# A change to a kernel

A Trainium2 kernel in raw Bass. Each change is traced through the code before it is run; then its result is given, and at the end why.

## The inputs

The reference program's inputs, by name, type and shape:

~~~text
L0_attn_x: float32 [2, 1024, 128]
L0_attn_Wq: float32 [128, 128]
L0_attn_Wk: float32 [128, 128]
L0_attn_Wv: float32 [128, 128]
L0_attn_Wo: float32 [128, 128]
L0_attn_Wd: float32 [1, 128]
L0_attn_bd: float32 [1]
L0_attn_out_scale: float32 [1]
L0_ffn_routers: float32 [4, 128, 16]
L0_ffn_W1: float32 [16, 128, 512]
L0_ffn_W2: float32 [16, 512, 128]
L1_attn_W_ctrl: float32 [128, 864]
L1_attn_b_ctrl: float32 [864]
L1_attn_W_block: float32 [64, 2, 2]
L1_attn_qconv_w: float32 [128, 4]
L1_attn_kconv_w: float32 [128, 4]
L1_attn_vconv_w: float32 [128, 4]
L1_attn_rms_m_w: float32 [8]
L1_attn_rms_v_w: float32 [128]
L1_attn_W_out: float32 [256, 128]
L1_attn_b_out: float32 [128]
L1_ffn_router_w: float32 [8, 128]
L1_ffn_router_b: float32 [8]
L1_ffn_expert_w: float32 [8, 128, 128]
L1_ffn_expert_b: float32 [8, 128]
~~~

## The kernel

This version passes the check below. Parts that the changes do not touch are left out, as marked.

~~~python
import math
import concourse.bass as bass
from concourse import mybir
from contextlib import ExitStack
F32 = mybir.dt.float32
BF16 = mybir.dt.bfloat16
I32 = mybir.dt.int32
ALU = mybir.AluOpType
ACT = mybir.ActivationFunctionType
AX_X = mybir.AxisListType.X
def build(nc, ins, out):
    x_in = ins["L0_attn_x"]
    B, S, D = x_in.shape
    P = 128
    N = B * S
    NT = N // P
    TB = S // P
    routers, W1, W2 = ins["L0_ffn_routers"], ins["L0_ffn_W1"], ins["L0_ffn_W2"]
    L, _, E = routers.shape
    FF = W1.shape[2]
# ... lines 21 to 23 left out
    G = 4
    NG = NT // G
# ... lines 26 to 28 left out
    E1 = ins["L1_ffn_expert_w"].shape[0]
    HD = ins["L1_attn_rms_m_w"].shape[0]
    H = D // HD
# ... lines 32 to 34 left out
    OFF = [sum(sizes[:n]) for n in range(len(sizes) + 1)]
    C = N // P
    NC = S // C
    CG = 8
# ... lines 39 to 46 stand in the diff
    y_dram = nc.dram_tensor("results", [N + NS * P, D], F32, kind="Internal")
    with ExitStack() as ctx:
        def sb(name, shape, dt=F32):
            return ctx.enter_context(nc.sbuf_tensor(name, shape, dt))
        def sem(name):
            return ctx.enter_context(nc.semaphore(name))
        PS = ctx.enter_context(nc.psum_tensor("PS", [P, 8, 512], F32))
        W1s = sb("W1s", [P, E * FF])
        W2s = sb("W2s", [P, E * FC * D])
        xres = sb("xres", [P, NT, D])
        xrow = sb("xrow", [P, NT, XW])
        xcur = xrow[:, :, 0:D]
        xT = sb("xT", [P, N])
# ... lines 60 to 62 left out
        kT = sb("kT", [P, N])
# ... lines 64 to 67 left out
        ident = sb("ident", [P, P])
# ... lines 69 to 72 left out
        after = sb("after", [P, P])
# ... lines 74 to 117 left out
        ewT = sb("ewT", [P, E1 * D])
# ... lines 119 to 123 left out
        plane_tmp = sb("plane_tmp", [P, S])
# ... lines 125 to 129 left out
        wblk = sb("wblk", [P, 4])
        nwblk = sb("nwblk", [P, 4])
# ... lines 132 to 140 left out
        perm = sb("perm", [P, P])
        seqmean = sb("seqmean", [P, B])
        eps_col = sb("eps_col", [P, 1])
        eps_kq = sb("eps_kq", [P, 1])
# ... lines 145 to 147 left out
        nstd = selbuf[:, :].rearrange("p (n m) -> p n m", n=2)
# ... lines 149 to 153 left out
        y0 = sb("y0", [P, VC + 1, 2])
        lg1 = tcmpbuf[:, :].rearrange("p (n t e) -> p n t e", n=4, e=E1)
        sel = selbuf[:, :].rearrange("p (t e) -> p t e", t=NT)
        rev1 = rev[:, E - E1:E]
        U = 2 * S
        u = [W1s[:, n * U:(n + 1) * U] for n in range(4)] + [W2s[:, n * U:(n + 1) * U] for n in range(4)]
        pre = W1s[:, 0:3 * B * (K - 1 + S)].rearrange("p (n b t) -> p n b t", n=3, b=B)
        post = [u[4], u[5], u[6]]
        sqb = u[7]
# ... lines 163 to 168 stand in the diff
        Qc = kT[:, :].rearrange("p (t h i) -> p t h i", t=C, h=H)
        Vc = vtok[:, :, :].rearrange("p t (h i) -> p t h i", h=H)
        bKc = wdec[:, :, :].rearrange("p b (t h i) -> p (b t) h i", h=H, i=HD)
        xcur_f = xrow[:, :, :].rearrange("p t d -> p (t d)")[:, 0:N]
        X = [v.rearrange("p (c h i) -> p c h i", h=H, i=HD) for v in (xcur_f, u[0])]
        tmp = u[1].rearrange("p (c h i) -> p c h i", h=H, i=HD)
        aX = u[2].rearrange("p (c h i) -> p c h i", h=H, i=HD)
        qX = [v.rearrange("p (c h i) -> p c h i", h=H, i=HD) for v in (u[3], u[7])]
# ... lines 177 to 183 stand in the diff
        BDS = W1s[:, 2 * U:4 * U].rearrange("p (n b c m) -> p n b c m", n=2, b=B, c=CG)
        gate = u[5].rearrange("p (t d) -> p t d", d=D)
        vproj = u[6].rearrange("p (t d) -> p t d", d=D)
        vT = zneg
        vsq = slotbuf[:, 0:U].rearrange("p (r t) -> p r t", r=2)
        vstd, vinv = mx[:, :].rearrange("p (b t) -> p b t", b=B), first
        scaled = u[6].rearrange("p (n e o) -> p n e o", n=2, e=E1)
# ... lines 191 to 255 left out
        pa_mm = sem("pa_mm")
        pa_ev = sem("pa_ev")
        pd_mm = sem("pd_mm")
# ... lines 259 to 261 left out
        conv_done = sem("conv_done")
        post_ready = sem("post_ready")
        ang_red = sem("ang_red")
# ... lines 265 to 271 stand in the diff
        sel_ready = sem("sel_ready")
        x_new = sem("x_new")
        ax_ready = sem("ax_ready")
        r_ready = sem("r_ready")
        rT_mm = sem("rT_mm")
        rT_ev = sem("rT_ev")
        trans_mm = sem("trans_mm")
        trans_ev = sem("trans_ev")
# ... lines 280 to 285 left out
        y1_mm = sem("y1_mm")
        y1_ev = sem("y1_ev")
        ysum_mm = sem("ysum_mm")
        ysum_ev = sem("ysum_ev")
        o_ready = sem("o_ready")
        planes_ready = sem("planes_ready")
        vec_done = sem("vec_done")
        y0_ready = sem("y0_ready")
        v_ready = [sem(f"v_ready{r}") for r in range(2)]
# ... lines 295 to 301 left out
        gate_ev = sem("gate_ev")
        eb_mm = sem("eb_mm")
        eb_ev = sem("eb_ev")
# ... lines 305 to 318 left out
        TWO_PI = 2 * math.pi
        TWO_PI_HI = 6.28125
        TWO_PI_LO = TWO_PI - TWO_PI_HI
        PI_DOWN = 3.1415925
        ROUND = 1.5 * 2 ** 23
# ... lines 324 to 330 left out
        def _(sp):
            for g in range(NG):
                sp.dma_start(xres[:, g * G:(g + 1) * G, :], x_tiles[:, g * G:(g + 1) * G, :]).then_inc(ld_x[g], 16)
# ... lines 334 to 342 left out
            sp.dma_start(W1s[:, :].rearrange("d (e f) -> d e f", e=E), W1.rearrange("e d f -> d e f")).then_inc(ld_w1, 16)
# ... lines 344 to 347 left out
            def load(dst, src):
                sp.dma_start(dst, src).then_inc(ld_l1, 16)
# ... lines 350 to 354 left out
            for n, w in enumerate("kqv"):
                load(taps[:, n, :], ins[f"L1_attn_{w}conv_w"][:, :])
                part = OFF[{"q": 3, "k": 4, "v": 5}[w]]
# ... lines 358 to 372 left out
            for l in range(L):
                def load_tile(i, c):
# ... lines 375 to 379 left out
                    src = xs_tiles[l][:, bass.ds(k, 1), :].rearrange("p t d -> p (t d)") if not isinstance(k, int) \
                        else xs_tiles[l][:, k, :]
                    sp.dma_start(xring[:, r, :], src).then_inc(ld_tile[r], 16)
# ... lines 383 to 390 left out
                for g in range(NG):
                    tt = slice(g * G, (g + 1) * G)
                    sp.dma_start(xcur[:, tt, :], y_tiles[:, tt, :]).then_inc(ld_tok[g], 16)
            sp.wait_ge(pads, 1)
            for t in range(G):
                sp.dma_start(ebias[32 * t:32 * t + E1, t, :], ins["L1_ffn_expert_b"][:, :]).then_inc(ld_ebias, 16)
            out_tiles = out.rearrange("b (t p) d -> p (b t) d", p=P)
            for n, g in enumerate(ORDER):
                sp.wait_ge(x3_ready, n + 1)
                sp.dma_start(out_tiles[:, g * G:(g + 1) * G, :], xres[:, g * G:(g + 1) * G, :]).then_inc(st_out, 16)
            sp.wait_ge(st_out, 16 * NG)
        @block.gpsimd
        def _(pool):
            seq = [0]
            def step(ins_):
                seq[0] += 1
                ins_.then_inc(pool_seq, 1)
                pool.wait_ge(pool_seq, seq[0])
# ... lines 409 to 482 left out
            M4 = mpl.rearrange("p r i (c t) -> p r i c t", t=VL)
            Z3 = zneg.rearrange("p r (c t) -> p r c t", t=VL)
            def vec_step(t):
                for r in range(2):
                    seq[0] += 1
                    pool.tensor_tensor(vprod[:, r, :, :, :], M4[:, r, :, :, t].unsqueeze(2).to_broadcast([P, 2, 2, VC]),
                                       M4[:, :, :, :, t - 1], ALU.mult).then_inc(pool_seq, 1)
                step(pool.tensor_tensor(yprod[:, :, :, :], M4[:, :, :, :, t],
                                        Z3[:, :, :, t - 1].unsqueeze(1).to_broadcast([P, 2, 2, VC]), ALU.mult))
                seq[0] += 1
                pool.tensor_tensor(M4[:, :, :, :, t], vprod[:, :, 0, :, :], vprod[:, :, 1, :, :],
                                   ALU.add).then_inc(pool_seq, 1)
                step(pool.tensor_tensor(ysum[:, :, :], yprod[:, :, 0, :], yprod[:, :, 1, :], ALU.add))
                o = pool.tensor_tensor(Z3[:, :, :, t], ysum[:, :, :], Z3[:, :, :, t], ALU.subtract)
                if t < VL - 1:
# ... lines 498 to 525 stand in the diff
                pool.wait_ge(x_new, t + 1)
                if t >= 2:
                    pool.wait_ge(rT_mm, t - 1)
                pool.tensor_tensor(qX[t % 2], X[(t + 1) % 2], Qc[:, t, :, :].unsqueeze(1).to_broadcast([P, 2 * HD, H, HD]),
                                   ALU.mult).then_inc(r_ready, 1)
                if t == 0:
                    step(pool.tensor_scalar(swt[:, :, :], swt[:, :, :], 1.0, None, ALU.subtract))
                elif t == 1:
                    pool.tensor_tensor(zneg, zneg, swt[:, :, :], ALU.mult).then_inc(planes_ready, 1)
                    pool.wait_ge(planes_ready, 1)
                    step(pool.tensor_scalar(Z3[:, :, :, 0], Z3[:, :, :, 0], -1.0, None, ALU.mult))
# ... lines 537 to 548 stand in the diff
                    pool.wait_ge(corr_mm, B * CG * (g - 1))
                for b in range(B):
                    pool.wait_ge(s_ready[b], CG * (g + 1) - 1)
                    c0 = b * NC + g * CG
                    pool.tensor_tensor(BDS[:, g % 2, b, :, :].rearrange("p c (j h) -> p (c j) h", h=H),
# ... lines 554 to 569 stand in the diff
            def step(ins_):
                seq[0] += 1
                ins_.then_inc(dve_seq, 1)
                dve.wait_ge(dve_seq, seq[0])
            def norm_mean(n, g):
                tt = slice(g * G, (g + 1) * G)
# ... lines 576 to 583 left out
                dve.tensor_tensor(xcur[:, tt, :], xres[:, tt, :], stat[:, 0, tt].unsqueeze(2).to_broadcast([P, G, D]),
                                  ALU.subtract).then_inc(centred, 1)
            def norm_var(n, g):
                tt = slice(g * G, (g + 1) * G)
# ... lines 588 to 590 left out
                dve.tensor_scalar(stat[:, 1, tt], stat[:, 1, tt], 1.0 / D, 1e-5, ALU.mult, ALU.add).then_inc(ln_var, 1)
            def norm_scale(n, g):
                tt = slice(g * G, (g + 1) * G)
# ... lines 594 to 609 left out
            def route(l):
# ... lines 611 to 613 left out
                if l == 0:
                    dve.tensor_scalar(ldec[:, 0, :], lg[:, :, E], bd[:, 0:1], None, ALU.add).then_inc(dec_eps, 1)
                step(dve.tensor_reduce(mx[:, :], lg[:, :, 0:E], AX_X, ALU.max))
                dve.tensor_tensor(sh[:, :, :], lg[:, :, 0:E], mx[:, :].unsqueeze(2).to_broadcast([P, NT, E]),
                                  ALU.subtract).then_inc(shifted, 1)
# ... lines 619 to 647 left out
            def attention(b):
# ... lines 649 to 666 left out
                for g in range(TB // G):
                    dve.wait_ge(proj_mm, b * (TB // G) + g + 1)
                    tt = slice(b * TB + g * G, b * TB + (g + 1) * G)
                    dve.scalar_tensor_tensor(out=xres[:, tt, :], in0=PS[:, 6 + g, :].rearrange("p (t d) -> p t d", t=G),
                                             scalar=oscale[:, 0:1], in1=xres[:, tt, :],
                                             op0=ALU.mult, op1=ALU.add).then_inc(attn_added, 1)
            def prepare():
                dve.wait_ge(ld_l1, LD_L1)
                dve.wait_ge(consts1, 1)
                for n in range(2):
                    dve.wait_ge(pd_mm, n + 1)
                    dve.tensor_copy(ewT[:, n * 512:(n + 1) * 512], PS[:, 6 + n, :]).then_inc(pd_ev, 1)
                dve.tensor_copy(wmrow16[:, :, :], wmrow[:, :].unsqueeze(2).to_broadcast([1, HD, H])).then_inc(diag_ready, 1)
# ... lines 680 to 682 left out
                dve.wait_ge(pd_mm, 3)
# ... lines 684 to 686 left out
            def tile_dve(l, i, c):
                k = i * R + c
                at = l * NS
                if c < NS:
# ... lines 691 to 693 left out
                    dve.tensor_copy(w1st[:, c % 2, :], W1s[:, bass.ds(w, FF)]).then_inc(w1_staged, 1)
# ... lines 695 to 706 left out
            for l in range(L):
# ... lines 708 to 711 left out
                if l == 0:
                    dve.wait_ge(dec_sig, 1)
                    dve.tensor_scalar(ldec[:, 1, :], ldec[:, 1, :], 1e-8, None, ALU.add).then_inc(dec_eps, 1)
# ... lines 715 to 728 left out
            job = [3]
            def bank():
                dve.wait_ge(pd_mm, job[0] + 1)
                job[0] += 1
                return PS[:, 6 + (job[0] - 1) % 2, :]
            def conv(n):
                dve.wait_ge(pa_ev, CTRL_EV[n])
                dve.wait_ge(pads, 1)
                o = post[n].rearrange("p (b t) -> p b t", b=B)
                step(dve.tensor_scalar(o, pre[:, n, :, 0:S], taps[:, n, 0:1], None, ALU.mult))
                for j in range(1, K):
                    c = dve.scalar_tensor_tensor(out=o, in0=pre[:, n, :, j:j + S], scalar=taps[:, n, j:j + 1], in1=o,
                                                 op0=ALU.mult, op1=ALU.add)
                    if j < K - 1:
                        step(c)
# ... lines 744 to 764 stand in the diff
            dve.wait_ge(pd_ev, job[0])
            step(dve.tensor_reduce(mx[:, :], lg1[:, 0, :, :], AX_X, ALU.max))
            dve.tensor_tensor(lg1[:, 1, :, :], lg1[:, 0, :, :], mx[:, :].unsqueeze(2).to_broadcast([P, NT, E1]),
                              ALU.subtract).then_inc(sh1, 1)
            dve.wait_ge(sh1, 1)
            step(dve.scalar_tensor_tensor(out=lg1[:, 3, :, :], in0=lg1[:, 1, :, :], scalar=0.0,
                                          in1=rev1.unsqueeze(1).to_broadcast([P, NT, E1]),
# ... lines 772 to 784 left out
            dve.wait_ge(pa_ev, PA_ALL)
            def expert_sum(g):
                tt = slice(g * G, (g + 1) * G)
                dve.wait_ge(ysum_mm, (g + 1) * G)
                dve.tensor_tensor(xres[:, tt, :], xres[:, tt, :], PS[:, 6 + g % 2, :].rearrange("p (t d) -> p t d", t=G),
                                  ALU.add).then_inc(ysum_ev, 1)
            for t in range(C):
# ... lines 792 to 796 left out
                step(dve.tensor_tensor(tmp, pred[:, :, :].unsqueeze(3).to_broadcast([P, 2 * HD, H, HD]),
                                       bKc[:, t, :, :].unsqueeze(1).to_broadcast([P, 2 * HD, H, HD]), ALU.mult))
                if t >= G + 2 and t % G == 2:
                    expert_sum(t // G - 1)
                dve.wait_ge(ax_ready, t + 1)
                if t >= 2:
                    dve.wait_ge(r_ready, t - 1)
                dve.tensor_tensor(xn, aX, tmp, ALU.subtract).then_inc(x_new, 1)
# ... lines 805 to 816 stand in the diff
                                  PT[:, :, b * NC:b * NC + CG].rearrange("p i c -> p c i").unsqueeze(3).to_broadcast([P, CG, HD, H]),
                                  headof[:, :].unsqueeze(1).unsqueeze(1).to_broadcast([P, CG, HD, H]),
# ... lines 819 to 827 stand in the diff
                                             in1=y0[:, c + 1, :], op0=ALU.mult, op1=ALU.add)
                if c < VC - 1:
                    step(o)
                else:
                    o.then_inc(y0_ready, 1)
                    dve.wait_ge(y0_ready, 1)
            def vec_final(n):
                t4 = sinp.rearrange("p (c t) -> p c t", t=VL)
                if n % 2 == 0:
                    step(dve.tensor_tensor(t4, M4[:, 1, n // 2, :, :],
                                           y0[:, 0:VC, n // 2].unsqueeze(2).to_broadcast([P, VC, VL]), ALU.mult))
                elif n == 1:
                    step(dve.tensor_tensor(Z3[:, 1, :, :], Z3[:, 1, :, :], t4, ALU.add))
                else:
                    dve.tensor_tensor(Z3[:, 1, :, :], Z3[:, 1, :, :], t4, ALU.add).then_inc(v_ready[1], 1)
            dve.wait_ge(trans_ev, 6)
# ... lines 844 to 846 left out
            for c in range(1, NC - 1):
                for b in range(B):
# ... lines 849 to 858 stand in the diff
            g = NC // CG - 1
            dve.wait_ge(corr_mm, B * CG * (g - 1))
            for b in range(B):
                dve.wait_ge(s_ready[b], NC - 1)
                c0 = b * NC + g * CG
                dve.tensor_tensor(BDS[:, g % 2, b, :, :].rearrange("p c (j h) -> p (c j) h", h=H),
                                  Sall[:, c0:c0 + CG, :].rearrange("p c j -> p (c j)").unsqueeze(2).to_broadcast([P, CG * HD, H]),
                                  headof[:, :].unsqueeze(1).to_broadcast([P, CG * HD, H]),
                                  ALU.mult).then_inc(bds_last, 1)
            def reads(n):
                half = ORDER[n]
                dve.wait_ge(corr_mm, B * (NC // 2 if half % 2 == 0 else NC))
                src = PS[:, half, :].rearrange("p (c t) -> p c t", t=C)
                cc = slice(half * (P // NG), (half + 1) * (P // NG))
                dve.tensor_tensor(oT[:, half * 512:(half + 1) * 512].rearrange("p (c t) -> p c t", t=C), src,
                                  olocT[:, :, cc].rearrange("p t c -> p c t"), ALU.add).then_inc(o_ready, 1)
# ... lines 875 to 886 left out
            def result(n):
                half = ORDER[n]
                tt = slice(half * G, (half + 1) * G)
                dve.wait_ge(out_mm, n + 1)
                dve.wait_ge(vp_ev, NG)
                dve.wait_ge(gate_ev, NG)
# ... lines 893 to 895 left out
                dve.tensor_tensor(xres[:, tt, :], xres[:, tt, :], xcur[:, tt, :], ALU.add).then_inc(x3_ready, 1)
# ... lines 897 to 913 left out
        def _(act):
            def layernorm(n):
                for g in range(NG + 1):
# ... lines 917 to 920 left out
                    if g:
                        tt = slice((g - 1) * G, g * G)
                        act.wait_ge(ln_var, n * NG + g)
                        act.activation(stat[:, 2, tt], stat[:, 1, tt], ACT.Sqrt).then_inc(ln_std, 1)
            layernorm(0)
            def tokens_T(l):
                for g in range(NG):
                    act.wait_ge(xt_tr, l * NG + g + 1)
                    act.activation(xT[:, g * 512:(g + 1) * 512], PS[:, g % 2, :], ACT.Copy).then_inc(xt_ready, 1)
            def qkv():
                for n in range(3 * NG):
# ... lines 932 to 938 left out
                    act.activation(dst, bank, ACT.Copy).then_inc(qkv_ready, 1)
            def attention(b):
                for j in reversed(range(TB)):
# ... lines 942 to 945 left out
                    act.activation(wdec[:, n % 2, 0:w], dist[:, S - w:S], ACT.Exp,
                                   scale=ldec[:, 2, b * TB + j:b * TB + j + 1]).then_inc(decay_w, 1)
                act.wait_ge(ret_mm, (b + 1) * TB)
                for h in range(S // 512):
                    if b:
                        act.wait_ge(proj_mm, b * (TB // G))
                    act.activation(retT[:, h * 512:(h + 1) * 512], PS[:, 4 + h, :], ACT.Copy).then_inc(ret_ev, 1)
            def tile_act(l, i, c):
# ... lines 954 to 960 left out
                if c >= 2:
# ... lines 962 to 966 left out
                    act.activation(yring[:, r, :], PS[:, 4 + c % 2, 0:D], ACT.Copy,
                                   scale=slot_w[:, r:r + 1]).then_inc(y_ev, 1)
            for l in range(L):
# ... lines 970 to 972 left out
                if l == 0:
                    act.wait_ge(dec_eps, 1)
                    act.activation(ldec[:, 1, :], ldec[:, 0, :], ACT.Sigmoid).then_inc(dec_sig, 1)
# ... lines 976 to 990 left out
            job = [0]
            def evac(dst, func, **more):
                act.wait_ge(pa_mm, job[0] + 1)
                act.activation(dst, PS[:, 2 + job[0] % 4, :], func, **more).then_inc(pa_ev, 1)
                job[0] += 1
            def plane(n, dst, func):
                for h in range(S // 512):
                    evac(dst[:, h * 512:(h + 1) * 512], func, bias=pbias[:, n:n + 1])
            def ctrl(n):
                for b in range(B):
                    for h in range(S // 512):
                        a = K - 1 + h * 512
                        evac(pre[:, n, b, a:a + 512], ACT.Identity, bias=cbias[:, n:n + 1])
            def silu(n):
                act.wait_ge(conv_done, n + 1)
                act.activation(post[n], post[n], ACT.Silu).then_inc(post_ready, 1)
                act.wait_ge(post_ready, n + 1)
            def square(n):
# ... lines 1009 to 1051 stand in the diff
            act.wait_ge(sh1, 1)
            act.activation(lg1[:, 2, :, :], lg1[:, 1, :, :], ACT.Exp).then_inc(ex1, 1)
            act.wait_ge(ab_ready, 1)
            evac(selT, ACT.Copy)
            act.wait_ge(conv_done, 3)
            def reads_evac(g):
# ... lines 1058 to 1060 left out
                tt = slice(g * G, (g + 1) * G)
                act.activation(qeffT[:, tt, :].rearrange("p t c -> p (t c)"), PS[:, g % 2, :], ACT.Copy).then_inc(rT_ev, 1)
                act.activation(olocT[:, tt, :].rearrange("p t c -> p (t c)"), PS[:, 2 + g % 2, :], ACT.Copy).then_inc(rT_ev, 1)
            act.wait_ge(ab_ready, 1)
            act.wait_ge(xstate0, 1)
            def expert_scale(t):
                if t >= 2:
                    act.wait_ge(ysum_mm, t - 1)
                act.wait_ge(y1_mm, t + 1)
                act.wait_ge(sel_ready, 1)
                for e in range(E1):
                    o = act.activation(scaled[:, t % 2, e, :], PS[:, 4 + e // 4, e % 4 * D:(e % 4 + 1) * D], ACT.Copy,
                                       scale=sel[:, t, e:e + 1])
                o.then_inc(y1_ev, 1)
            for t in range(C):
                if t:
                    act.wait_ge(x_new, t)
                for h in range(H):
                    o = act.activation(aX[:, :, h, :], X[t % 2][:, :, h, :],
                                       ACT.Copy, scale=ab[:, t, h:h + 1])
                o.then_inc(ax_ready, 1)
                if t % G == 1 and t > G:
                    reads_evac(t // G - 1)
                if 2 <= t < 2 + NG:
                    g = t - 2
# ... lines 1086 to 1094 stand in the diff
            for n in range(2):
                trans_evac(n, PT[:, 4 * n:4 * n + 4, :].rearrange("p i c -> p (i c)"))
            for n in range(2):
                trans_evac(2 + n, QT0[:, n * 512:(n + 1) * 512])
# ... lines 1099 to 1101 left out
            act.wait_ge(trans_ev, 6)
# ... lines 1103 to 1111 left out
            for g in range(1, NC // CG):
# ... lines 1113 to 1119 left out
                if g == 4:
                    for r in range(2):
                        act.wait_ge(v_ready[r], 1)
                        act.wait_ge(v_ready[1 - r], 1)
                        act.activation(vsq[:, r, :], vT[:, r, :], ACT.Square).then_inc(vsq_ready, 1)
                if g == 5:
                    act.wait_ge(vms_mm, 1)
                    act.activation(vstd[:, :], PS[:, 1, 0:NT].rearrange("p (t b) -> p b t", b=B), ACT.Sqrt,
                                   bias=eps_col[:, 0:1]).then_inc(vstd_ready, 1)
# ... lines 1129 to 1136 left out
            def roots(n):
                half = ORDER[n]
                act.wait_ge(oms_mm, n + 1)
                act.activation(ostd[:, half * G * H:(half + 1) * G * H], PS[:, 4 + n % 2, 0:G * H], ACT.Sqrt,
                               bias=eps_col[:, 0:1]).then_inc(ostd_ready, 1)
            def spread(n):
                half = ORDER[n]
                act.wait_ge(oinv_ready, n + 1)
                act.activation(oinvx[:, half * 512:(half + 1) * 512].rearrange("p (t j h) -> p t j h", j=HD, h=H),
                               oinv[:, half * G * H:(half + 1) * G * H].rearrange("p (t h) -> p t h", h=H)
                               .unsqueeze(2).to_broadcast([P, G, HD, H]), ACT.Copy).then_inc(oinvx_ready, 1)
# ... lines 1148 to 1160 left out
        def _(pe):
# ... lines 1162 to 1205 left out
            def attention(b):
# ... lines 1207 to 1235 left out
                for g in range(TB // G):
                    pe.wait_ge(ret_ev, b * (S // 512) + g + 1)
# ... lines 1238 to 1241 left out
            def prepare():
                pe.wait_ge(ld_l1, LD_L1)
                pe.wait_ge(pos_ready, B + 1)
                for n in range(2):
                    for e in range(4):
                        m = pe.transpose(PS[:, 6 + n, e * D:(e + 1) * D], ew_raw[:, n * 4 + e, :], ident[:, :])
                    m.then_inc(pd_mm, 1)
                pe.wait_ge(diag_ready, 1)
                pe.wait_ge(pd_ev, 1)
                pe.matmul(PS[:, 6, 0:1], wmrow16[0:1, :, :].rearrange("p i h -> p (i h)"), ident[0:1, 0:1],
                          start=True, stop=True).then_inc(pd_mm, 1)
                pe.wait_ge(pd_ev, 3)
            def tile_mm(l, i, c):
                k = i * R + c
                at = l * NS
                if c < NS:
                    pe.wait_ge(ld_tile[c % R], passed(l, i, c) * 16)
                    pe.transpose(PS[:, c % 2, 0:P], xring[:, c % R, 0:D], ident[:, :]).then_inc(x_tr, 1)
# ... lines 1260 to 1306 left out
            def abank():
                n = aj[0]
                aj[0] += 1
                if n >= 4:
                    pe.wait_ge(pa_ev, n - 3)
                return PS[:, 2 + n % 4, :]
            def dbank():
# ... lines 1314 to 1317 left out
            def plane(first_col, stride):
                for h in range(S // 512):
                    o = abank()
                    for b in range(B):
                        m = pe.matmul(o[b * 64:(b + 1) * 64, :], wc[:, first_col:first_col + 63 * stride + 1:stride],
                                      xT[:, b * S + h * 512:b * S + (h + 1) * 512], start=True, stop=True)
                    m.then_inc(pa_mm, 1)
            def ctrl(part):
                for g in range(NG):
                    pe.matmul(abank(), wc[:, OFF[part]:OFF[part + 1]], xT[:, g * 512:(g + 1) * 512],
                              start=True, stop=True).then_inc(pa_mm, 1)
            def by_step(v, t):
                return v.rearrange("p (c t) -> p t c", t=C)[:, t, :]
            def sumsq(n):
                o = abank()
                pe.wait_ge(sq_ready, n + 1)
                for t in range(C):
                    m = pe.matmul(o[:, t * H:(t + 1) * H], by_step(sqb, t), headsel[:, :], start=True, stop=True)
                m.then_inc(pa_mm, 1)
            def chunks(v, bank, done):
                for g in range(NG):
                    o = bank()
# ... lines 1340 to 1348 stand in the diff
            for t in range(C):
# ... lines 1350 to 1360 stand in the diff
                m = pe.matmul(o[:, t * E1:(t + 1) * E1], xT[:, t * P:(t + 1) * P], rw1[:, :], start=True, stop=True)
            m.then_inc(pd_mm, 1)
            pe.wait_ge(post_ready, 3)
            chunks(post[2], abank, pa_mm)
            o = abank()
            pe.wait_ge(sel_ready, 1)
            for g in range(NG):
                m = pe.transpose(o[:, g * P:(g + 1) * P], sel[:, g * G:(g + 1) * G, :].rearrange("p t e -> p (t e)"),
                                 ident[:, :])
# ... lines 1370 to 1375 stand in the diff
                if n == 0 and g >= 2:
                    pe.wait_ge(ysum_ev, g - 1)
                if n == 0 and g == 1:
                    pe.wait_ge(gate_ev, NG)
# ... lines 1380 to 1397 stand in the diff
                    for n in range(G):
                        tt = t * G + n
                        pe.matmul(PS[:, 7, n * D:(n + 1) * D], xT[:, tt * P:(tt + 1) * P], wc[:, OFF[8]:OFF[9]],
                                  start=True, stop=False)
# ... lines 1402 to 1407 stand in the diff
                        m = pe.matmul(PS[:, 2 * n + g % 2, (t % G) * P:(t % G + 1) * P],
# ... lines 1409 to 1427 stand in the diff
                    pe.wait_ge(rT_ev, 2 * (NG - 1))
                if g >= 2:
                    pe.wait_ge(eb_ev, g - 1)
                pe.matmul(PS[:, 2 * (g % 2), :], selT[:, g * P:(g + 1) * P], ebias.rearrange("p t o -> p (t o)"),
                          start=True, stop=True).then_inc(eb_mm, 1)
            def correct(b, c):
                g = c // CG
                if c == 0 and b == 0:
                    pe.wait_ge(rT_ev, 2 * NG)
                    pe.wait_ge(eb_ev, NG)
# ... lines 1438 to 1454 left out
            def vec_proj(n):
# ... lines 1456 to 1460 left out
                half = slice(b * 64, (b + 1) * 64)
                for t in range(G):
                    tb = ORDER[n] % 2 * G + t
                    for r in range(2):
# ... lines 1465 to 1478 stand in the diff
                    pe.wait_ge(bd_first, B)
                elif c % CG == 0:
                    pe.wait_ge(bd_ready, c // CG)
                for b in range(B):
                    pe.wait_ge(s_ready[b], c)
                    pe.matmul(PS[:, 4 + b, 0:HD], BD[:, (c // CG) % 2, b, c % CG, :], Sall[:, b * NC + c, :],
# ... lines 1485 to 1490 stand in the diff
                    vec_proj(c - VINV)
                if VINV + 5 <= c < VINV + 7:
                    vec_proj(c - VINV - 3)
# ... lines 1494 to 1498 left out
            def mean_squares(n):
# ... lines 1500 to 1503 left out
                for t in range(G):
                    tt = half * G + t
# ... lines 1506 to 1508 left out
            def turn(n):
# ... lines 1510 to 1513 left out
                for t in range(G):
                    tt = half * G + t
                    m = pe.transpose(PS[:, 6 + n % 2, t * P:(t + 1) * P], oinvx[:, tt * P:(tt + 1) * P], ident[:, :])
                m.then_inc(oinv_tr, 1)
            def project(n):
                half = ORDER[n]
                pe.wait_ge(m_ready, n + 1)
                for t in range(G):
                    tt = half * G + t
# ... lines 1523 to 1563 left out
~~~

## The check

Each version is built for the chip and then run in the instruction-level simulator with its race detector on. The run must end, and the outputs must be finite and agree with the reference within bounds. A version can fail by a data race, a semaphore race, a deadlock, NaN or inf, wrong values, a read of memory that it has not written, or a refusal by the build. The simulator fills memory that was never written with NaN and refuses most reads of bytes that still belong to an earlier tile. The race detector takes semaphore waits and drains, with what follows from them, as order. Queue order serves between TensorE's matmuls and transposes, except in the row-tile case below; on another engine it does not order a compute instruction's write after an earlier compute instruction's read, whatever the distance. It also counts as data races, when nothing orders them, two engines on one PSUM bank and 32-partition quadrant, reads included; two matmuls from different row tiles of one tiling mode into one bank and quadrant; and two Pool instructions in which different Q7 cores both read or both write the same 16 partitions, the cores being counted from each operand's start partition. A wait on an engine's compute instruction covers its earlier compute instructions. Most reads of SBUF or PSUM bytes last written under another tensor's name are refused, padding included.

## Change 1, to the kernel above

~~~diff
--- before.py
+++ after.py
@@ -39,8 +39,10 @@
     VL = 32
     VC = S // VL
     ORDER = (0, 2, 1, 3)
+    BIAS_AT = range(2, 2 + 2 * NG, 2)
+    VSTART = 6
     VSUM, VINV = 29, 35
-    CTRL_EV, LEN_EV = (4, 10, 19), (15, 24)
+    CTRL_EV, LEN_EV = (6, 10, 14), (19, 24)
     assert B * NC == P and B * (D // 2) == P and OFF[-1] == NCTRL
     assert D == P and (NS - PRE) % R == 0 and PRE > R
     xs_dram = [nc.dram_tensor(f"sorted_x{l}", [NS * P, XW], F32, kind="Internal") for l in range(L)]
@@ -163,6 +165,7 @@
         u0p, u1p = swt[:, 0, :], swt[:, 1, :]
         angp, kp, cosp = retT[:, :], dist[:, :], cosb[:, :]
         sinp = kp
+        cos_part = (plane_tmp[:, :], angp, W1s[:, 7 * S:8 * S], cosp)
         mpl = slotbuf[:, :].rearrange("p (r i t) -> p r i t", r=2, i=2)
         zneg = hbuf[:, :].rearrange("p (r t) -> p r t", r=2)
         Kc = qT[:, :].rearrange("p (t h i) -> p t h i", t=C, h=H)
@@ -177,7 +180,7 @@
         qeffT = u[4].rearrange("p (t c) -> p t c", t=C)
         olocT = swt[:, :, :].rearrange("p b (t c) -> p (b t) c", c=P)
         PT = qT[:, 0:S].rearrange("p (i c) -> p i c", i=HD)
-        QT0 = kT[:, S:U]
+        QT0 = u[2][:, 0:S]
         QT = qT[:, S:U].rearrange("p (j c) -> p j c", j=HD)
         Sall = kT[:, 0:S].rearrange("p (c j) -> p c j", j=HD)
         BD = W1s[:, 0:2 * U].rearrange("p (n b c m) -> p n b c m", n=2, b=B, c=CG)
@@ -265,7 +268,7 @@
         sincos = sem("sincos")
         cos_ready = sem("cos_ready")
         prod_ready = sem("prod_ready")
-        prod_used = sem("prod_used")
+        len_ready = sem("len_ready")
         bk_ready = sem("bk_ready")
         sh1 = sem("sh1")
         ex1 = sem("ex1")
@@ -498,28 +501,19 @@
                     step(o)
                 else:
                     o.then_inc(vec_done, 1)
-            low = mpl[:, 0, 0, :]
-            pool.wait_ge(pa_ev, 6)
-            step(pool.tensor_scalar(kp, angp, 1.0 / TWO_PI, ROUND, ALU.mult, ALU.add))
-            step(pool.tensor_scalar(kp, kp, ROUND, None, ALU.subtract))
-            for part in (TWO_PI_HI, TWO_PI_LO):
-                step(pool.tensor_scalar(low, kp, -part, None, ALU.mult))
-                step(pool.tensor_tensor(angp, angp, low, ALU.add))
-            pool.tensor_scalar(angp, angp, PI_DOWN, -PI_DOWN, ALU.min, ALU.max).then_inc(ang_red, 1)
             pool.wait_ge(sincos, 2)
             step(pool.tensor_tensor(cosp, cosp, cosp, ALU.mult))
             pool.tensor_scalar(cosp, cosp, -2.0, 1.0, ALU.mult, ALU.add).then_inc(cos_ready, 1)
+            for n in range(4):
+                r, i = n % 2, n // 2
+                pool.wait_ge(prod_ready, 2 * (n + 1))
+                pool.wait_ge(pa_ev, LEN_EV[0] - 1)
+                step(pool.tensor_tensor(mpl[:, r, i, :], mpl[:, r, i, :], cos_part[n], ALU.add))
+                step(pool.tensor_tensor(mpl[:, r, i, :], mpl[:, r, i, :], (u0p, u1p)[r], ALU.mult))
             pool.wait_ge(pd_ev, 4 + NG)
             pool.wait_ge(ab_ready, 1)
             pool.tensor_tensor(bKc, Kc, ab[:, :, H:2 * H].unsqueeze(3).to_broadcast([P, C, H, HD]),
                                ALU.mult).then_inc(bk_ready, 1)
-            for n in range(4):
-                r, i = n % 2, n // 2
-                pool.wait_ge(prod_ready, 2 * (n + 1))
-                pool.tensor_tensor(mpl[:, r, i, :], mpl[:, r, i, :], (plane_tmp[:, :], angp)[n % 2],
-                                   ALU.add).then_inc(prod_used, 1)
-                pool.wait_ge(prod_used, n + 1)
-                step(pool.tensor_tensor(mpl[:, r, i, :], mpl[:, r, i, :], (u0p, u1p)[r], ALU.mult))
             pool.wait_ge(pa_ev, LEN_EV[1] - 1)
             pool.wait_ge(pd_ev, 4 + 2 * NG)
             for t in range(C):
@@ -537,12 +531,12 @@
                 else:
                     for v in range(2 * t - 3, 2 * t - 1):
                         vec_step(v)
-            for v in range(2 * C - 3, VL):
-                vec_step(v)
             pool.wait_ge(r_ready, C)
             step(pool.memset(Sall[:, 0:1, :], 0.0))
             pool.memset(Sall[:, NC:NC + 1, :], 0.0).then_inc(s0_ready, 1)
             pool.wait_ge(s0_ready, 1)
+            for v in range(2 * C - 3, VL):
+                vec_step(v)
             t4 = angp.rearrange("p (c t) -> p c t", t=VL)
             for g in range(NC // CG - 1):
                 if g >= 2:
@@ -554,16 +548,15 @@
                                        Sall[:, c0:c0 + CG, :].rearrange("p c j -> p (c j)").unsqueeze(2).to_broadcast([P, CG * HD, H]),
                                        headof[:, :].unsqueeze(1).to_broadcast([P, CG * HD, H]),
                                        ALU.mult).then_inc(bds_ready, 1)
-                if g == 1 or g == 2:
-                    i = g - 1
+                if g == 1:
                     pool.wait_ge(y0_ready, 1)
-                    step(pool.tensor_tensor(t4, M4[:, 0, i, :, :],
-                                            y0[:, 0:VC, i].unsqueeze(2).to_broadcast([P, VC, VL]), ALU.mult))
-                    o = pool.tensor_tensor(Z3[:, 0, :, :], Z3[:, 0, :, :], t4, ALU.add)
-                    if i == 0:
-                        step(o)
-                    else:
-                        o.then_inc(v_ready[0], 1)
+                    for i in range(2):
+                        step(pool.tensor_tensor(t4, M4[:, 0, i, :, :],
+                                                y0[:, 0:VC, i].unsqueeze(2).to_broadcast([P, VC, VL]), ALU.mult))
+                        o = pool.tensor_tensor(Z3[:, 0, :, :], Z3[:, 0, :, :], t4, ALU.add)
+                        if i == 0:
+                            step(o)
+                    o.then_inc(v_ready[0], 1)
         @block.vector
         def _(dve):
             seq = [0]
@@ -744,21 +737,34 @@
                 c.then_inc(conv_done, 1)
                 dve.wait_ge(conv_done, n + 1)
             def unit(n, dst):
-                dve.wait_ge(pa_ev, LEN_EV[n])
-                step(dve.reciprocal(nstd[:, n, :], nstd[:, n, :]))
                 for g in range(NG):
                     inv = nstd[:, n, g * G * H:(g + 1) * G * H]
                     dve.tensor_tensor(dst[:, g * G:(g + 1) * G, :, :].rearrange("p t h i -> p (t h) i"),
                                       bank().rearrange("p (m i) -> p m i", i=HD),
                                       inv.unsqueeze(2).to_broadcast([P, G * H, HD]), ALU.mult).then_inc(pd_ev, 1)
                 dve.wait_ge(pd_ev, job[0])
+            dve.wait_ge(pa_ev, 2)
+            step(dve.tensor_scalar(kp, angp, 1.0 / TWO_PI, ROUND, ALU.mult, ALU.add))
+            step(dve.tensor_scalar(kp, kp, ROUND, None, ALU.subtract))
+            step(dve.scalar_tensor_tensor(out=angp, in0=kp, scalar=-TWO_PI_HI, in1=angp, op0=ALU.mult, op1=ALU.add))
+            step(dve.scalar_tensor_tensor(out=angp, in0=kp, scalar=-TWO_PI_LO, in1=angp, op0=ALU.mult, op1=ALU.add))
+            dve.tensor_scalar(angp, angp, PI_DOWN, -PI_DOWN, ALU.min, ALU.max).then_inc(ang_red, 1)
             conv(0)
-            conv(1)
             dve.tensor_tensor(abraw[:, :, :], bank().rearrange("p (t h) -> p t h", t=C),
                               abbias[:, :].unsqueeze(1).to_broadcast([P, C, 2 * H]), ALU.add).then_inc(pd_ev, 1)
             dve.wait_ge(pd_ev, job[0])
+            conv(1)
+            dve.wait_ge(cos_ready, 1)
+            for n in range(4):
+                r, i = n % 2, n // 2
+                a, w = wblk[:, 2 * i:2 * i + 1], wblk[:, 2 * i + 1:2 * i + 2]
+                dve.tensor_scalar(mpl[:, r, i, :], sinp, a if r else nwblk[:, 2 * i + 1:2 * i + 2], None,
+                                  ALU.mult).then_inc(prod_ready, 1)
+                dve.tensor_scalar(cos_part[n], cosp, w if r else a, None, ALU.mult).then_inc(prod_ready, 1)
+            conv(2)
+            dve.wait_ge(len_ready, 1)
+            step(dve.reciprocal(nstd, nstd))
             unit(0, Kc)
-            conv(2)
             unit(1, Qc)
             dve.tensor_tensor(lg1[:, 0, :, :], bank()[:, 0:NT * E1].rearrange("p (t e) -> p t e", t=NT),
                               rb1[:, :].unsqueeze(1).to_broadcast([P, NT, E1]), ALU.add).then_inc(pd_ev, 1)
@@ -805,12 +811,6 @@
                 dve.wait_ge(x_new, t + 1)
             expert_sum(NG - 1)
             dve.wait_ge(ysum_ev, NG)
-            for g in range(NG):
-                tt = slice(g * G, (g + 1) * G)
-                dve.wait_ge(eb_mm, g + 1)
-                dve.tensor_tensor(xres[:, tt, :], xres[:, tt, :], PS[:, 2 * (g % 2), :].rearrange("p (t d) -> p t d", t=G),
-                                  ALU.add).then_inc(eb_ev, 1)
-            dve.wait_ge(eb_ev, NG)
             dve.wait_ge(trans_ev, 2)
             for b in range(B):
                 dve.tensor_tensor(BD[:, 0, b, :, :].rearrange("p c (i h) -> p c i h", h=H),
@@ -819,9 +819,16 @@
                                   ALU.mult).then_inc(bd_first, 1)
             M4 = mpl.rearrange("p r i (c t) -> p r i c t", t=VL)
             Z3 = zneg.rearrange("p r (c t) -> p r c t", t=VL)
-            dve.wait_ge(vec_done, 1)
             step(dve.memset(y0[:, 0, :], 0.0))
+            def expert_bias(g):
+                tt = slice(g * G, (g + 1) * G)
+                dve.wait_ge(eb_mm, g + 1)
+                dve.tensor_tensor(xres[:, tt, :], xres[:, tt, :], PS[:, 2 * (g % 2), :].rearrange("p (t d) -> p t d", t=G),
+                                  ALU.add).then_inc(eb_ev, 1)
+                dve.wait_ge(eb_ev, g + 1)
             def vec_start(c):
+                if c == 0:
+                    dve.wait_ge(vec_done, 1)
                 step(dve.scalar_tensor_tensor(out=y0[:, c + 1, :], in0=M4[:, :, 0, c, VL - 1], scalar=y0[:, c, 0:1],
                                               in1=Z3[:, :, c, VL - 1], op0=ALU.mult, op1=ALU.add))
                 o = dve.scalar_tensor_tensor(out=y0[:, c + 1, :], in0=M4[:, :, 1, c, VL - 1], scalar=y0[:, c, 1:2],
@@ -849,10 +856,12 @@
                     dve.wait_ge(scan_mm[b], c)
                     dve.tensor_tensor(Sall[:, b * NC + c + 1, :], PS[:, 4 + b, 0:HD], QT[:, :, b * NC + c],
                                       ALU.add).then_inc(s_ready[b], 1)
-                    if 2 * (c - 1) + b < VC:
-                        vec_start(2 * (c - 1) + b)
-                if VC // 2 < c <= VC // 2 + 4:
-                    vec_final(c - VC // 2 - 1)
+                    if 0 <= 2 * (c - VSTART) + b < VC:
+                        vec_start(2 * (c - VSTART) + b)
+                if c - 1 in BIAS_AT:
+                    expert_bias(BIAS_AT.index(c - 1))
+                if 0 <= c - VSTART - VC // 2 < 4:
+                    vec_final(c - VSTART - VC // 2)
                 if c == VINV:
                     dve.wait_ge(vstd_ready, 1)
                     dve.reciprocal(vinv[:, :], mx[:, :]).then_inc(vinv_ready, 1)
@@ -1009,43 +1018,31 @@
                 if n:
                     act.wait_ge(pa_mm, LEN_EV[0])
                 act.activation(sqb, post[n], ACT.Square).then_inc(sq_ready, 1)
-            def length(n):
-                act.wait_ge(pa_mm, LEN_EV[n])
-                act.activation(nstd[:, n, :], PS[:, 2 + job[0] % 4, 0:C * H], ACT.Sqrt, bias=eps_kq[:, 0:1]).then_inc(pa_ev, 1)
+            def length2(n):
+                act.wait_ge(pa_mm, job[0] + 1)
+                act.activation(nstd[:, n, :], PS[:, 2 + job[0] % 4, 0:C * H], ACT.Copy).then_inc(pa_ev, 1)
                 job[0] += 1
-            def products(n):
-                r, i = n % 2, n // 2
-                a, w = 2 * i, 2 * i + 1
-                if n >= 2:
-                    act.wait_ge(prod_used, n - 1)
-                act.activation(mpl[:, r, i, :], sinp, ACT.Copy,
-                               scale=(wblk[:, a:a + 1] if r else nwblk[:, w:w + 1])).then_inc(prod_ready, 1)
-                act.activation((plane_tmp[:, :], angp)[n % 2], cosp, ACT.Copy,
-                               scale=(wblk[:, w:w + 1] if r else wblk[:, a:a + 1])).then_inc(prod_ready, 1)
+            plane(4, angp, ACT.Identity)
             ctrl(0)
-            plane(4, angp, ACT.Identity)
             ctrl(1)
-            plane(0, u0p, ACT.Sigmoid)
-            plane(1, u1p, ACT.Sigmoid)
-            silu(0)
-            square(0)
-            length(0)
+            ctrl(2)
             act.wait_ge(ang_red, 1)
             act.activation(cosp, angp, ACT.Sin, scale=0.5).then_inc(sincos, 1)
             act.activation(sinp, angp, ACT.Sin).then_inc(sincos, 1)
+            plane(0, u0p, ACT.Sigmoid)
+            plane(1, u1p, ACT.Sigmoid)
             act.wait_ge(pd_ev, 4)
             act.activation(ab[:, :, :], abraw[:, :, :], ACT.Sigmoid).then_inc(ab_ready, 1)
-            ctrl(2)
+            silu(0)
+            square(0)
+            length2(0)
             silu(1)
             square(1)
-            act.wait_ge(cos_ready, 1)
-            products(0)
-            products(1)
             plane(2, zneg[:, 0, :], ACT.Silu)
             plane(3, zneg[:, 1, :], ACT.Silu)
-            length(1)
-            products(2)
-            products(3)
+            length2(1)
+            act.wait_ge(pa_ev, job[0])
+            act.activation(nstd, nstd, ACT.Sqrt, bias=eps_kq[:, 0:1]).then_inc(len_ready, 1)
             silu(2)
             for g in range(NG):
                 evac(Vc[:, g * G:(g + 1) * G, :, :].rearrange("p t h i -> p (t h i)"), ACT.Copy)
@@ -1086,9 +1083,7 @@
                     act.wait_ge(gate_mm, g + 1)
                     act.activation(gate[:, g * G:(g + 1) * G, :].rearrange("p t d -> p (t d)"), PS[:, 7, :],
                                    ACT.Sigmoid).then_inc(gate_ev, 1)
-                if t:
-                    expert_scale(t - 1)
-            expert_scale(C - 1)
+                expert_scale(t)
             def trans_evac(n, dst):
                 act.wait_ge(trans_mm, n + 1)
                 act.activation(dst, PS[:, (4, 5, 6, 7, 6, 7)[n], :], ACT.Copy).then_inc(trans_ev, 1)
@@ -1340,9 +1335,10 @@
                     for t in range(G):
                         m = pe.transpose(o[:, t * P:(t + 1) * P], by_step(v, g * G + t), ident[:, :])
                     m.then_inc(done, 1)
+            plane(OFF[1], 1)
             ctrl(4)
-            plane(OFF[1], 1)
             ctrl(3)
+            ctrl(5)
             plane(OFF[0], 2)
             plane(OFF[0] + 1, 2)
             o = dbank()
@@ -1350,11 +1346,10 @@
                 m = pe.matmul(o[:, t * 2 * H:(t + 1) * 2 * H], by_step(xT[:, :], t), wc[:, OFF[6]:OFF[8]], start=True, stop=True)
             m.then_inc(pd_mm, 1)
             sumsq(0)
-            chunks(post[0], dbank, pd_mm)
-            ctrl(5)
             plane(OFF[2], 2)
             plane(OFF[2] + 1, 2)
             sumsq(1)
+            chunks(post[0], dbank, pd_mm)
             chunks(post[1], dbank, pd_mm)
             o = dbank()
             for t in range(NT):
@@ -1370,6 +1365,13 @@
             m.then_inc(pa_mm, 1)
             pe.wait_ge(pa_ev, PA_ALL)
             pe.wait_ge(pd_ev, dj[0])
+            def experts(t):
+                if t:
+                    pe.wait_ge(y1_ev, t)
+                for n in range(E1 * D // 512):
+                    m = pe.matmul(PS[:, 4 + n, :], xT[:, t * P:(t + 1) * P], ewT[:, n * 512:(n + 1) * 512],
+                                  start=True, stop=True)
+                m.then_inc(y1_mm, 1)
             def expert_sum(t):
                 pe.wait_ge(y1_ev, t + 1)
                 g, n = t // G, t % G
@@ -1380,18 +1382,33 @@
                 for e in range(E1):
                     m = pe.matmul(PS[:, 6 + g % 2, n * D:(n + 1) * D], ident[:, :], scaled[:, t % 2, e, :], start=(e == 0), stop=(e == E1 - 1))
                 m.then_inc(ysum_mm, 1)
+            def transitions():
+                pe.wait_ge(x_new, C)
+                for n in range(4):
+                    if n == 2:
+                        pe.wait_ge(ysum_ev, NG - 1)
+                    elif n == 3:
+                        pe.wait_ge(ysum_ev, NG)
+                    for i in range(4):
+                        x = X[C % 2]
+                        if n < 2:
+                            src = x.rearrange("p c h i -> p (c h) i")[:, 0:P, n * 4 + i]
+                        else:
+                            src = x[:, HD + (n - 2) * 4 + i, :, :].rearrange("p h i -> p (h i)")
+                        m = pe.transpose(PS[:, 4 + n, i * P:(i + 1) * P], src, ident[:, :])
+                    m.then_inc(trans_mm, 1)
+                for n in range(2):
+                    pe.wait_ge(trans_ev, 3 + n)
+                    pe.matmul(PS[:, 6 + n, :], perm[:, :], QT0[:, n * 512:(n + 1) * 512],
+                              start=True, stop=True).then_inc(trans_mm, 1)
+            experts(0)
             for t in range(C):
                 g = t // G
                 if t % G == 0 and g >= 2:
                     pe.wait_ge(rT_ev, 2 * (g - 1))
-                if t:
-                    pe.wait_ge(y1_ev, t)
-                for n in range(E1 * D // 512):
-                    m = pe.matmul(PS[:, 4 + n, :], xT[:, t * P:(t + 1) * P], ewT[:, n * 512:(n + 1) * 512],
-                                  start=True, stop=True)
-                m.then_inc(y1_mm, 1)
-                if t:
-                    expert_sum(t - 1)
+                if t < C - 1:
+                    experts(t + 1)
+                expert_sum(t)
                 if t < NG:
                     if t:
                         pe.wait_ge(gate_ev, t)
@@ -1402,6 +1419,8 @@
                         m = pe.matmul(PS[:, 7, n * D:(n + 1) * D], ones_row[0:1, :], ogbias[0:1, :],
                                       start=False, stop=True)
                     m.then_inc(gate_mm, 1)
+                if t == C - 1:
+                    transitions()
                 pe.wait_ge(r_ready, t + 1)
                 for n in range(2):
                     for i in range(HD):
@@ -1409,19 +1428,6 @@
                                       qX[t % 2].rearrange("p c h i -> p (c h) i")[:, n * P:(n + 1) * P, i], ident[:, :],
                                       start=(i == 0), stop=(i == HD - 1))
                 m.then_inc(rT_mm, 1)
-            pe.wait_ge(x_new, C)
-            pe.wait_ge(gate_ev, NG)
-            expert_sum(C - 1)
-            pe.wait_ge(ysum_ev, NG)
-            for n in range(4):
-                for i in range(4):
-                    x = X[C % 2]
-                    if n < 2:
-                        src = x.rearrange("p c h i -> p (c h) i")[:, 0:P, n * 4 + i]
-                    else:
-                        src = x[:, HD + (n - 2) * 4 + i, :, :].rearrange("p h i -> p (h i)")
-                    m = pe.transpose(PS[:, 4 + n, i * P:(i + 1) * P], src, ident[:, :])
-                m.then_inc(trans_mm, 1)
             def expert_bias(g):
                 if g == 0:
                     pe.wait_ge(ld_ebias, 16 * G)
@@ -1465,14 +1471,6 @@
                         m = pe.matmul(PS[:, 1 + 2 * b, t * D:(t + 1) * D], vT[half, r, tb * P:(tb + 1) * P], wo_v[half, r, :],
                                       start=(r == 0), stop=(r == 1))
                 m.then_inc(vp_mm, 1)
-            expert_bias(0)
-            expert_bias(1)
-            for n in range(2):
-                pe.wait_ge(trans_ev, 3 + n)
-                pe.matmul(PS[:, 6 + n, :], perm[:, :], QT0[:, n * 512:(n + 1) * 512],
-                          start=True, stop=True).then_inc(trans_mm, 1)
-            expert_bias(2)
-            expert_bias(3)
             pe.wait_ge(trans_ev, 6)
             for c in range(1, NC - 1):
                 if c == 1:
@@ -1485,6 +1483,8 @@
                               start=True, stop=True).then_inc(scan_mm[b], 1)
                     if c >= 2 * CG:
                         correct(b, c - 2 * CG)
+                if c in BIAS_AT:
+                    expert_bias(BIAS_AT.index(c))
                 if c == VSUM:
                     vec_squares()
                 if VINV <= c < VINV + 2:
~~~

### Trace

1. Hunks, in diff order.
   - Constants: BIAS_AT, VSTART, CTRL_EV (6,10,14), LEN_EV (19,24).
   - `cos_part`: plane_tmp, angp, W1s[:, 7S:8S], cosp.
   - QT0 moves from kT to u[2].
   - Semaphore prod_used goes, len_ready comes.
   - Pool: angle reduction leaves; the adds and multiplies on mpl move earlier; the Sall memsets precede the last vec_steps; both y0 corrections fall in g == 1.
   - DVE: takes the angle reduction and the products; one reciprocal over nstd; expert_bias and vec_start are spread over the scan.
   - ACT: new evacuation order, length2, one Sqrt, expert_scale(t) unshifted.
   - PE: new job order, experts one ahead, transitions() in the last trip, expert_bias in the scan.

2. Sizes. `B * NC == P`, `B * (D // 2) == P` and D == P give B = 2 and NC = 64. ORDER has four entries, so NG = 4, C = NT = 16, S = 1024, U = 2048. E1 * D fills two banks.

3. Do the job counts still match? ACT order: plane(4) 2, ctrl(0) 6, ctrl(1) 10, ctrl(2) 14, planes 0 and 1 reach 18, length2(0) 19, planes 2 and 3 reach 23, length2(1) 24. PE: plane 2, ctrl(4) 6, ctrl(3) 10, ctrl(5) 14, two planes 18, sumsq 19, two planes 23, sumsq 24. Contents and constants agree, and the banks `2 + n % 4` follow both counters. Closed.

4. Can the front end deadlock? ACT stops at `act.wait_ge(ang_red, 1)` after pa_ev 14. DVE reaches ang_red from `dve.wait_ge(pa_ev, 2)`. ACT then waits pd_ev 4, which follows conv(0) (pa_ev 6) and the pd_mm 4 matmuls, issued by PE after planes 0 and 1. Those planes are evacuated by ACT before its pd_ev wait. silu(1) needs conv_done 2, which needs pa_ev 10. DVE then waits cos_ready, fed by Pool from sincos 2. conv(2) needs only pa_ev 14, and len_ready needs sumsq(1), whose sq_ready 2 follows conv(1). No cycle.

5. The moved products on DVE:
   `dve.tensor_scalar(mpl[:, r, i, :], sinp, ...).then_inc(prod_ready, 1)`
   `dve.tensor_scalar(cos_part[n], cosp, w if r else a, None, ALU.mult).then_inc(prod_ready, 1)`
   Trip n = 0 reads cosp and writes plane_tmp. n = 1 reads cosp and writes angp. n = 2 reads cosp and writes W1s[:, 7168:8192]. n = 3 reads cosp and writes cosp itself.
   - angp: its last readers are the two ACT Sin instructions; sincos 2, then Pool, then cos_ready order the write. Closed.
   - W1s from 7S: `pre` ends at 6S + 6(K-1), and its printed writers and readers do not show a reach to 7S. The release of the layer-0 weights runs partly through left-out lines, so no finding is placed there.
   - cosp: Pool's last write is `.then_inc(cos_ready, 1)` and DVE waits for it, so the reads are ordered.

6. Is the n = 3 write of cosp ordered after the n = 0, 1 and 2 reads of cosp? The last DVE wait before the loop is `dve.wait_ge(cos_ready, 1)`. In the loop both instructions carry an increment of prod_ready, but DVE never waits on prod_ready; only Pool does. No `step` wraps them, and no bank() call, with its pd_mm wait, is inside. Between the n = 2 read of all S columns of cosp and the n = 3 write of the same columns lies one instruction, the mpl product, also without a wait.
   The check counts queue order on DVE as no order for a write after an earlier read, at any distance. The operation's own in-place read is one instruction and is harmless, but the three earlier reads belong to other instructions. The values would likely be right, yet the pair is unordered. The Trainium skill's VectorE page likewise warns that its DRAIN does not make same-engine read-after-write safe; it gives no guarantee for this direction to rest on. The suspicion stands: a data race on cosb.

7. Does Pool's activity supply an order by a roundabout path? Pool's `pool.wait_ge(prod_ready, 2 * (n + 1))` observes completion of the reads, but DVE waits on nothing from Pool between n = 0 and n = 3. The old version had the guard `act.wait_ge(prod_used, n - 1)` on ACT, and prod_used has gone. No path exists, on any schedule.

8. Pool's side: n = 3 waits prod_ready 8, so the cosp product is complete before the add. u0p and u1p are complete at `LEN_EV[0] - 1` = 18. Each mpl add is stepped before its multiply. Closed.

9. The nstd work: ACT writes both halves by length2, waits `pa_ev, job[0]` = 24, takes Sqrt in place and signals len_ready; DVE waits, then steps the reciprocal before unit(0). Legal and ordered.

10. The expert pipeline: experts(0) gives y1_mm 1, and ACT trip 0 gives y1_ev 1. PE trip 0 then issues experts(1) and expert_sum(0). In trip 1 PE waits gate_ev 1, given by ACT trip 2, which needs x_new 2 and gate_mm 1, both available; ACT's expert_scale(1) needs y1_mm 2, issued in PE trip 0. In trip 4 PE waits gate_ev 4, given by ACT trip 5; its needs include x_new 5, gate_mm 4 from PE trip 3 and, for reads_evac(0), whose waits are left out, the rT work of PE trips 0 to 3. No cycle appears in the printed lines.

11. transitions() at t = 15 waits x_new 16. DVE needs ax_ready 16 and r_ready 14 for it, both reachable without PE's last rT group. Banks 4 and 5 are free at y1_ev 16, bank 6 at ysum_ev 3, bank 7 at ysum_ev 4. QT0 now aliases aX, last read by the DVE subtract behind x_new 16, so `trans_evac(2, ...)` is ordered through trans_mm. Closed.

12. The scan: bias trips are c = 2, 4, 6, 8 on PE, and DVE takes each when its c is 3, 5, 7, 9. correct begins at c = 16, after eb_ev 4. vec_start runs from c = 6 to 21 and waits vec_done, which Pool reaches without the scan. Pool's g == 1 increments bds_ready before it waits y0_ready, so `correct` is not starved. Step 4's kind of cycle does not occur.

13. Weighing: counts, banks and waits hold in the printed lines. The one fault is the n = 3 in-place product on cosp, unordered after three earlier DVE reads on every schedule, and reached before the scan. The forecast is a data race report there.

Verdict before the run: it fails with a data race (chance of passing: 10 in 100).

### Result

The version passed the check.

## Why change 1 passed

A near version failed with a data race:

~~~text
RaceCondition: Single-core race (core 0)
WRITE(kT) without proper synchronization with prior op READ(kT) which is Pool instruction #424, but this WRITE is only synchronized with Pool instructions through #411.
Prior Instruction I-1535 :  PL TensorTensor wait:S[rT_mm]>=14 out=[dt.float32@W2s_set+6144:[[8192, 128], [1, 2048]]] in=[dt.float32@xrow_set:[[2080, 128], [1, 2048]], dt.float32@kT_set+1920:[[2048, 128], [0, 16], [1, 128]]] op=AluOpType.mult  update:S[r_ready]++1
[cut]
~~~

From that version to this one:

~~~diff
--- before.py
+++ after.py
@@ -181,5 +181,5 @@
         olocT = swt[:, :, :].rearrange("p b (t c) -> p (b t) c", c=P)
         PT = qT[:, 0:S].rearrange("p (i c) -> p i c", i=HD)
-        QT0 = kT[:, S:U]
+        QT0 = u[2][:, 0:S]
         QT = qT[:, S:U].rearrange("p (j c) -> p j c", j=HD)
         Sall = kT[:, 0:S].rearrange("p (c j) -> p c j", j=HD)
~~~

The easiest place to break is the early `transitions()`. Under `if t == C - 1:` PE waits `x_new, C` and, for banks 6 and 7, DVE's `ysum_ev`, before its wait for the 16th `r_ready`; neither follows that increment. `trans_mm` therefore does not cover Pool's t = 15 product.

The near version kept `QT0 = kT[:, S:U]`. Its message names the Pool read of `kT_set+1920` after `rT_mm` 14: t = 15, columns 1920 to 2047 of Qc. The write is likely `trans_evac(3, ...)`, whose columns 1536 to 2047 overlap that read; the message does not print the writer. The checker's rule, that only waits and drains order different engines, decides it.

`QT0 = u[2][:, 0:S]` moves the write onto aX. The last DVE read of aX carries `x_new` 16, which PE awaits before `trans_mm`. BDS[:, 0, 0] shares the new bytes, but its first Pool write waits `s_ready[b]` 7. That follows DVE's `dve.wait_ge(trans_ev, 6)`, hence both perm matmuls reading QT0. DVE's first BD write over u[0] is also safe: PE met `r_ready` 15, Pool's last read of u[0], before the transitions.

The trace in hindsight. Step 6 went wrong, step 7 found no ordering path "on any schedule", and step 13 called the product unordered "on every schedule". The line was `dve.tensor_scalar(cos_part[n], cosp, w if r else a, None, ALU.mult)` at n = 3, after three reads of cosp on the same engine. No printed DVE wait separates them, so the stated queue rule did point at a report, yet the run gave none. Why the checker accepts it is not shown; likely the instruction's own read of the same bytes matters, but that is not run separately. Step 6 also cited the skill's read-after-write warning, which concerns stale reads, not a later write overtaking a read, so it adds no support to the forecast.

Step 11 reached the deciding place and closed aX correctly, but missed that `BDS = W1s[:, 2 * U:4 * U]` covers the new QT0. The `s_ready` and `trans_ev` waits close that. The pass settles nothing about the chip for the cosp write.

To carry over. When a PE block is moved ahead of a wait, list every buffer its evacuations overwrite and check that the remaining waits cover each last reader. If a buffer is re-aliased for that, check both the old readers and the next writers of the new bytes.
